# A change to a kernel

A Trainium2 kernel in raw Bass for eight cores. Each change is traced through the code before it is run; then its result is given, and at the end why.

## The inputs

The reference program's inputs, by name, type and shape, before any split over the cores:

~~~text
L0_attn_u: float32 [2, 1024, 128]
L0_attn_in_proj_w: float32 [776, 128]
L0_attn_conv1d_w: float32 [512, 1, 7]
L0_attn_conv1d_b: float32 [512]
L0_attn_dt_bias: float32 [4]
L0_attn_A_log: float32 [4]
L0_attn_D_w: float32 [4, 256]
L0_attn_D_b: float32 [4]
L0_attn_rms_w: float32 [256]
L0_attn_outproj_w: float32 [128, 256]
L0_ffn_ln1_w: float32 [4, 128]
L0_ffn_ln2_w: float32 [4, 128]
L0_ffn_wq: float32 [4, 128, 1024]
L0_ffn_wk: float32 [4, 128, 256]
L0_ffn_wv: float32 [4, 128, 256]
L0_ffn_wo: float32 [4, 1024, 128]
L0_ffn_wr: float32 [4, 128, 8]
L0_ffn_wg: float32 [4, 8, 128, 256]
L0_ffn_wu: float32 [4, 8, 128, 256]
L0_ffn_wd: float32 [4, 8, 256, 128]
~~~

## The kernel

This version passes the check below. Parts that the changes do not touch are left out, as marked.

~~~python
from contextlib import ExitStack
import numpy as np
import concourse.bass as bass
from concourse import mybir
F32 = mybir.dt.float32
F32R = mybir.dt.float32r
BF16 = mybir.dt.bfloat16
U32 = mybir.dt.uint32
ALU = mybir.AluOpType
ACT = mybir.ActivationFunctionType
AX = mybir.AxisListType
CORES = 8
P = 128
BATCH, SEQ, DM = 2, 1024, 128
SHARE = CORES // BATCH
OWN = SEQ // SHARE
OT = OWN // P
NT = SEQ // P
CW = 512
NCH = SEQ // CW
CT = CW // P
SH, SP, SN = 4, 64, 64
DI = SH * SP
TAPS = 7
PAD = TAPS // 2
CONV_ORDER = [0, 3, 1, 2]
CONV_PE = [3, 2]
RMS_EPS = 1e-5
NCHUNK = NT
NV = 2 * NCHUNK
LAYERS, NH, NKV, HD, FF, NE = 4, 16, 4, 64, 256, 8
LAST = LAYERS - 1
REP = NH // NKV
QW = REP * HD
WQKV = QW + P
WLAY = 2 + NE + NKV * HD
THETA, EPS = 10000.0, 1e-5
CLIP = 100.0
ROT = HD // 2
R_PROB, R_STAGE = 4, 3
LAG_RECIP, LAG_T, LAG_SPREAD, LAG_PV, LAG_O, LAG_DOWN = 1, 3, 3, 5, 6, 2
QUADS = [
    (0, 1), (0, 3), (0, 2), (0, 0), (1, 3), (1, 1), (1, 0), (1, 2), (2, 0), (2, 3), (2, 1), (2, 2), (3, 2), (3, 3),
    (3, 0), (3, 1), (0, 5), (0, 6), (0, 4), (0, 7), (1, 7), (1, 4), (1, 6), (1, 5), (2, 7), (2, 6), (2, 5), (2, 4),
    (3, 7), (3, 6), (3, 5), (3, 4),
]
QUADS_LAST = [(0, 0), (1, 0), (0, 1), (1, 1), (2, 0), (2, 1), (3, 1), (3, 0)]
FIRST_HALVES = 2
OWN_QUERIES = {3: (0, 1), 4: (0,), 5: (1,)}
QUERY_SLOTS = 3
BLOCKS = list(dict.fromkeys((g, qt // CT) for g, qt in QUADS))
QKV_GROUPS = [(l, g) for l in range(LAST) for g, _ in BLOCKS] + [(LAST, g) for g in range(NKV)]
START = 71
GAP_LAST, GAP_HALVES, GAP_MOE = 12, 13, 16
POSITIONS = {
    ("qk_split", 0): -65, ("qk_split", 1): -40, ("norm", 0, 0): -14, ("tr", 0, 0): -12,
    ("qk", 0, 0, 0): (-11, 2, 3, 4), ("qk", 0, 2, 0): (-9, 2, 3, 4),
    ("qk", 1, 0, 0): (-8, 2, 5, 6), ("qk", 0, 1, 0): (-6, 2, 3, 4), ("qk_split", 2): -5,
    ("qk", 1, 1, 0): (-4, 2, 4, 5), ("qk", 1, 2, 0): (-2, 2, 3, 4), ("v", 0): 0, ("qk_split", 3): 1,
    ("v", 1): 1, ("norm", 0, 1): 6, ("qk", 2, 0, 0): (6, 5, 8, 9), ("tr", 0, 1): 10,
    ("qk", 2, 1, 0): (15, 2, 8, 9), ("qk", 2, 2, 0): (17, 1, 7, 10), ("qk_split", 4): 22,
    ("wo", 0, 0): 23, ("qk", 3, 0, 0): (26, 4, 9, 10), ("qk", 3, 1, 0): (29, 2, 10, 11),
    ("qk", 3, 2, 0): (34, 2, 8, 9), ("qk_split", 5): 38, ("wo", 1, 0): 38,
    ("qk", 0, 0, 1): (41, 1, 8, 9), ("v", 2): 43, ("qk", 0, 1, 1): (46, 2, 8, 9),
    ("qk", 0, 2, 1): (48, 3, 11, 12), ("v", 3): 51, ("wo", 2, 0): 55, ("qk_split", 6): 57,
    ("qk", 1, 0, 1): (59, 3, 7, 8), ("qk", 1, 1, 1): (63, 2, 4, 5), ("qk", 1, 2, 1): (66, 2, 4, 5),
    ("qk", 2, 0, 1): (69, 3, 4, 6), ("wo", 3, 0): 71, ("norm", 1, 0): 74, ("qk_split", 7): 75,
    ("tr", 1, 0): 76, ("qk", 2, 1, 1): (78, 1, 4, 5), ("rt", 0): 81, ("qk", 2, 2, 1): (82, 1, 5, 6),
    ("wo", 0, 1): 86, ("qk", 3, 0, 1): (95, 1, 4, 5), ("qk", 3, 2, 1): (98, 1, 5, 6),
    ("qk", 3, 1, 1): (99, 1, 4, 5), ("wo", 1, 1): 103, ("gu_split", 0): 108, ("wo", 2, 1): 122,
    ("gu_split", 1): 123, ("wo", 3, 1): 135, ("norm", 1, 1): 136, ("tr", 1, 1): 139, ("rt", 1): 141,
}
POSITIONS_LAST = {
    ("qk_split", 0): -62, ("qk_split", 1): -60, ("norm", 0, 0): -25, ("tr", 0, 0): -22,
    ("qk", 1, 0, 0): (-21, 1, 5, 8), ("qk", 0, 0, 0): (-16, 3, 5, 7), ("selh", 0): -14,
    ("qk", 0, 4, 0): (-12, 2, 4, 5), ("v", 0): -11, ("v", 1): -10, ("selx", 0): -9, ("norm", 0, 1): -8,
    ("qk", 1, 4, 0): (-8, 2, 5, 7), ("tr", 0, 1): -6, ("selh", 1): -4, ("qk", 0, 5, 0): (-3, 2, 4, 5),
    ("v", 2): -2, ("qk", 0, 0, 1): (0, 2, 5, 6), ("qk_split", 2): 3, ("selx", 1): 3,
    ("qk", 1, 0, 1): (4, 1, 4, 7), ("qk", 1, 5, 0): (7, 1, 4, 6), ("qk_split", 3): 8, ("v", 3): 11,
    ("qk", 2, 0, 0): (19, 2, 5, 6), ("qk", 2, 3, 0): (21, 2, 5, 6), ("qk", 3, 0, 0): (23, 2, 3, 4),
    ("qk", 2, 0, 1): (26, 2, 4, 5), ("qk", 3, 3, 0): (28, 1, 3, 4), ("gu_split", 0): 30,
    ("qk", 3, 0, 1): (31, 2, 4, 5), ("wo", 1, 0): 34, ("wo", 0, 0): 36, ("gu_split", 1): 37, ("wo", 2, 0): 47,
    ("wo", 3, 0): 49, ("norm", 1, 0): 50, ("tr", 1, 0): 54, ("rt", 0): 58,
}
POSITIONS_FIRST = {
    ("qk_split", 0): -57, ("norm", 0, 0): -30, ("x1", 1): -26, ("tr", 0, 0): -20,
    ("qk", 0, 0, 0): (-13, 2, 5, 6), ("qk_split", 1): -13, ("qk", 0, 2, 0): (-10, 1, 2, 6),
    ("qk", 0, 1, 0): (-9, 3, 4, 5), ("v", 1): -8, ("qk", 1, 1, 0): (-1, 3, 5, 6), ("qk_split", 2): 0,
    ("qk", 1, 0, 0): (2, 1, 5, 6), ("v", 0): 3, ("qk", 1, 2, 0): (5, 2, 3, 6), ("x1", 0): 6,
    ("qk", 2, 0, 0): (7, 1, 7, 9), ("qk", 2, 1, 0): (15, 1, 7, 8), ("qk", 2, 2, 0): (18, 3, 6, 9),
    ("qk_split", 3): 19, ("qk_split", 4): 20,
}
def make_schedule():
    slots, lags, first = [], {}, []
    def put(main=None):
        slots.append({"main": main, "side": None, "norm": None, "qk_split": None, "gu_split": None})
    for _ in range(START):
        put()
    for l in range(LAYERS):
        if l == LAST:
            for _ in range(GAP_LAST):
                put()
        first.append(len(slots))
        for n, (g, qt) in enumerate(QUADS_LAST if l == LAST else QUADS):
            if l == LAST and n == FIRST_HALVES:
                for _ in range(GAP_HALVES):
                    put()
            nk = (qt + 1) * CT if l == LAST else qt + 1
            for p in range(REP // 2):
                for hh in range(2):
# ... lines 111 to 120 left out
    for _ in range(10):
        put()
    def stand(k, field, what):
        assert slots[k][field] is None, (k, field, slots[k][field], what)
        slots[k][field] = what
# ... lines 126 to 142 left out
SLOTS, LAGS = make_schedule()
NS = len(SLOTS)
def numbered(what):
    found = [(k, what(s)) for k, s in enumerate(SLOTS) if what(s) is not None]
    return {thing: n for n, (_, thing) in enumerate(found)}, [k for k, _ in found]
def of_kind(field, kind):
    return lambda s: s[field] if s[field] and s[field][0] == kind else None
UNIT, UNIT_SLOT = numbered(of_kind("main", "unit"))
GU, GU_SLOT = numbered(of_kind("main", "gu"))
SIDE, SIDE_SLOT = numbered(lambda s: s["side"])
ITEM, ITEM_SLOT = numbered(of_kind("side", "qk"))
WO, WO_SLOT = numbered(of_kind("side", "wo"))
ROUTER, ROUTER_SLOT = numbered(of_kind("side", "rt"))
VALUES, _ = numbered(of_kind("side", "v"))
NORM, NORM_SLOT = numbered(lambda s: s["norm"])
GU_SPLIT, GU_SPLIT_SLOT = numbered(lambda s: s["gu_split"])
QK_SPLIT, QK_SPLIT_SLOT = numbered(lambda s: s["qk_split"])
UNITS, GUS, ITEMS = list(UNIT), list(GU), list(ITEM)
CHUNKS = [(n, part) for n, u in enumerate(UNITS) for part in range(2 if u[6] > CT else 1)]
CHUNK = {c: n for n, c in enumerate(CHUNKS)}
def last_chunk(n):
    return CHUNK.get((n, 1), CHUNK[n, 0])
def place_scores():
    used, places = [-1] * 4, []
    for n, u in enumerate(UNITS):
        sets = [(b,) for b in range(4)] if u[6] <= CT else [(0, 1), (2, 3)]
        banks = min(sets, key=lambda bs: (max(used[b] for b in bs), bs))
        places.append((banks[0], max(used[b] for b in banks)))
        for b in banks:
            used[b] = n
    return places
SCORES = place_scores()
def first_unit(l):
    return sum(u[1] < l for u in UNITS)
def first_gu(l):
    return sum(m[1] < l for m in GUS)
def out_of(n):
    _, l, g, qt, *_ = UNITS[n]
    return WO["wo", l, g, qt // CT if l < LAST else 0]
def tail(events, at, lag):
    return events[at - lag] if 0 <= at - lag < NS else None
def main_at(k, kind):
    m = SLOTS[k]["main"] if 0 <= k < NS else None
    return m if m and m[0] == kind else None
def side_at(k):
    return SLOTS[k]["side"] if 0 <= k < NS else None
def norm_at(k):
    return SLOTS[k]["norm"] if 0 <= k < NS else None
def items_at(k, stage):
    return [ev for ev in ITEMS if ITEM_SLOT[ITEM[ev]] + LAGS[ev][stage] == k]
def tiles_of(l, w, c):
    return OT if l == LAST and w == 1 else CT
def expert_width(l):
    return OWN if l == LAST else CW
def own_cols(what):
    halves = OWN_QUERIES[what]
    return slice(halves[0] * P, (halves[-1] + 1) * P)
def item_width(what):
    return 2 * P * len(OWN_QUERIES[what]) if what in OWN_QUERIES else CW
def query_slot(l, g, c):
    return g % 2 if l == LAST else (l * len(BLOCKS) + BLOCKS.index((g, c))) % QUERY_SLOTS
def qkv_of(ev):
    _, l, g, _, c = ev
    return l * len(BLOCKS) + (g if l == LAST else BLOCKS.index((g, c)))
def block_of(n):
    _, l, g, qt, *_ = UNITS[n]
    return ((l, g) if l == LAST else (l, BLOCKS.index((g, qt // CT)))), query_slot(l, g, qt // CT)
def scores_before(ev):
    _, l, g, what, c = ev
    if what == 0:
        done = [n for n, u in enumerate(UNITS) if u[1] < l and u[2] == g]
    else:
        block = (l, g) if l == LAST else (l, BLOCKS.index((g, c)))
        done = [n for n in range(len(UNITS)) if block_of(n)[0] < block and block_of(n)[1] == query_slot(l, g, c)]
    return done[-1] + 1 if done else 0
def build(nc, u_tok, u_feat, w_in, conv_w, w_scan_out, rope, rope_own, mask_own, select_own, w_attn, w_o, w_layer,
          w_gate_up, w_down, out):
    with ExitStack() as ctx:
        def sb(name, shape, dt=F32):
            return ctx.enter_context(nc.sbuf_tensor(name, shape, dt))
        def sem(name):
            return ctx.enter_context(nc.semaphore(name))
# ... lines 225 to 232 left out
        sin_t = sb("sin_t", [P, SEQ])
        cos_own = sb("cos_own", [P, OWN])
        sin_own = sb("sin_own", [P, OWN])
        own_T = sb("own_T", [P, OWN])
        select = sb("select", [P, CT, P])
        mask_b = sb("mask_b", [P, CW], BF16)
# ... lines 239 to 242 left out
        wo = sb("wo", [P, 2, 2, DM])
# ... lines 244 to 246 left out
        qs = sb("qs", [P, QUERY_SLOTS, REP, CW], F32R)
# ... lines 248 to 263 left out
        R_ROW = 32
# ... lines 265 to 276 left out
        ARENA = 23040
        arena = sb("arena", [P, ARENA])
        at = [0]
# ... lines 280 to 296 left out
        o_t = cut(2, 2, CW)
# ... lines 298 to 300 left out
        SCAN_END = at[0]
# ... lines 302 to 306 left out
        SEQP = SEQ + 2 * PAD
# ... lines 308 to 357 left out
        ps_s = ctx.enter_context(nc.psum_tensor("ps_s", [P, 2, 2 * CW], F32))
        ps_t = ctx.enter_context(nc.psum_tensor("ps_t", [P, 2, CW], F32))
        ps_o = ctx.enter_context(nc.psum_tensor("ps_o", [P, 2, CW], F32))
        def bank(i):
            if i < 4:
                return ps_s[:, i // 2, (i % 2) * CW:(i % 2 + 1) * CW]
            return (ps_t if i < 6 else ps_o)[:, i % 2, :]
        side_bank = bank(7)
        def head_rows(j):
            return ps_o[:, 0, j % 2 * 2 * P:(j % 2 + 1) * 2 * P].rearrange("p (a n) -> p a n", a=2)
        ps_scores = ps_s[:, :, :].rearrange("p a b -> p (a b)")
        def scores_of(n, lo, hi):
            return ps_scores[:, SCORES[n][0] * CW + lo:SCORES[n][0] * CW + hi]
# ... lines 371 to 432 left out
        s_side = sem("s_side")
# ... lines 434 to 474 left out
        block = ctx.enter_context(nc.Block())
        def scan_unit(v):
            c, d = v // 2, v % 2
            return c, d, c if d == 0 else NT - 1 - c
        def c_cols(t, d):
            return c_pad[:, d, t * P + 2 * d:t * P + 2 * d + P]
        def tiles_done(p):
            return slice(CT - 1 - p, CT + 1 + p, 2 * p + 1)
        conv_dve = [(0, 0, CW), (0, CW, CW), (1, 0, CW), (1, CW, CW), (2, 0, CW), (2, 3 * OWN, OWN)]
        conv_pe = [(3, 0, CW), (3, CW, CW), (2, CW, OWN)]
        unt_banks, so_banks = (3, 0, 1, 0), (2, 3, 2, 3)
        def heads(v):
            return v.rearrange("p (h e) -> p h e", h=SH)
        def item_of(buffer, ev):
            _, _, _, what, _ = ev
            place = buffer[:, ITEM[ev] % 2, 0:item_width(what)]
            return place.rearrange("p (a n) -> p a n", a=2) if what in OWN_QUERIES else place
        def item_table(ev, own, full):
            _, _, _, what, c = ev
            if what in OWN_QUERIES:
                return own[:, own_cols(what)].unsqueeze(1).to_broadcast([P, 2, item_width(what) // 2])
            return full[:, c * CW:(c + 1) * CW]
        def times_cosine(engine, ev):
            return engine.tensor_tensor(item_of(ra, ev), item_of(q_sb, ev), item_table(ev, cos_own, cos_t), ALU.mult)
        def times_sine(engine, ev):
            return engine.tensor_tensor(item_of(rb, ev), item_of(rb, ev), item_table(ev, sin_own, sin_t), ALU.mult)
        def high_parts(ev):
            _, l, g, what, c = ev
            b = query_slot(l, g, c)
            if what == 0:
                return [(k_hi[:, g, c * CW:(c + 1) * CW], lambda v: v)]
            top, bottom = slice(0, HD), slice(HD, P)
            if what not in OWN_QUERIES:
                return [(qs[rows, b, 2 * (what - 1) + h, :], lambda v, rows=rows: v[rows])
                        for h, rows in enumerate((top, bottom))]
            return [(qs[rows, b, 2 * pair + h, own_cols(what)], lambda v, rows=rows, pair=pair: v[rows, pair, :])
                    for h, rows in enumerate((top, bottom)) for pair in range(2)]
        def stream(l, w):
            return x_own if (l, w) == (LAST, 1) else x
        def clips_before(l, w, c):
            return NORM[l, w, c] - NCH
        N_RV = 13
        N_VAR = NT
        @block.sync
        def _(sp):
            sp.dma_start(wsm[:, 0:4 * P], w_in[:, 0:4 * P]).then_inc(s_in, 16)
# ... lines 521 to 530 left out
            sp.dma_start(sin_own[:, :], rope_own[1]).then_inc(s_own, 16)
            for n, part in enumerate(mask_parts):
                sp.dma_start(part, mask_own[:, n * OWN:(n + 1) * OWN]).then_inc(s_own, 16)
            def load_qkv(i):
                l, g = QKV_GROUPS[i]
                sp.dma_start(wqkv[:, i % 2, :], w_attn[l * NKV + g]).then_inc(s_wqkv[i % 2], 16)
            def load_wo(n):
                _, l, g, _ = list(WO)[n]
                sp.dma_start(wo[:, n % 2, :, :], w_o[l * NKV + g]).then_inc(s_wo[n % 2], 16)
            def load_layer(l):
                sp.dma_start(wlay[:, l % 2, :], w_layer[l]).then_inc(s_wl[l % 2], 16)
            def load_expert(j):
                sp.dma_start(w_stage[:, j % R_STAGE, :], w_gate_up[j // (NCH * NE) * NE + j % NE])\
                    .then_inc(s_we[j % R_STAGE], 16)
            def load_down(l):
                sp.dma_start(wd[:, :, :], w_down[l]).then_inc(s_wd, 16)
# ... lines 547 to 554 left out
            for k in range(NS):
                ev = side_at(k - 1)
                if ev and ev[0] == "qk":
                    i, w = ITEM[ev], item_width(ev[3])
                    sp.wait_ge(s_sf, SIDE[ev] + 1)
                    for n in range(P // ROT):
                        to, fr = slice(n * ROT, (n + 1) * ROT), slice((n ^ 1) * ROT, ((n ^ 1) + 1) * ROT)
# ... lines 562 to 567 left out
                if ev and ev[0] == "wo" and WO[ev] + 2 < len(WO):
                    sp.wait_ge(s_side, SIDE[ev] + 1)
                    load_wo(WO[ev] + 2)
                if ev and ev[0] == "rt" and ev[2] == NCH - 1 and ev[1] + 2 < LAYERS:
                    sp.wait_ge(s_side, SIDE[ev] + 1)
                    load_layer(ev[1] + 2)
                j = SLOTS[k]["gu_split"]
# ... lines 575 to 588 left out
            def fill(ap, value):
                steps[0] += 1
                pool.memset(ap, value).then_inc(s_cstep, 1)
            def keep(ap, pattern, base, ch, fill_value):
                pool.affine_select(out=ap, in_=ap, compare_op=ALU.is_ge, fill=fill_value, base=base,
                                   pattern=pattern, channel_multiplier=ch).then_inc(s_const, 1)
# ... lines 595 to 620 left out
            def root(n, tiles=slice(0, NT)):
                pool.wait_ge(s_var, n + 1)
                pool.tensor_tensor(rstd[:, tiles], var[:, tiles], neg_half[:, tiles], ALU.pow).then_inc(s_pow, 1)
# ... lines 624 to 654 left out
            def add_expert(m):
                _, l, c, e, _ = GUS[m]
                yi, dst, tiles = m // 2, stream(l, 1), slice(c * CT, c * CT + tiles_of(l, 1, c))
                pool.wait_ge(s_yw, yi + 1)
                if e:
                    pool.wait_ge(s_ya, yi)
                else:
                    pool.wait_ge(s_clip, clips_before(l, 1, c) + 1)
                pool.tensor_tensor(dst[:, tiles, :], dst[:, tiles, :], y_sb[:, yi % 2, 0:tiles_of(l, 1, c), :], ALU.add)\
                    .then_inc(s_ya, 1)
# ... lines 665 to 673 left out
        def _(act):
# ... lines 675 to 687 left out
            def silu(part):
# ... lines 689 to 700 left out
                else:
                    act.wait_ge(s_conv, conv_dve.index(part) + 1)
                    ins = act.activation(xbT[:, j, cols], xbT[:, j, cols], ACT.Silu)
                ins.then_inc(s_silu, 1)
# ... lines 705 to 730 left out
            def skip(t):
                for h in range(SH):
                    ins = act.activation(y[:, t, h * SP:(h + 1) * SP], xb[:, t, h * SP:(h + 1) * SP], ACT.Copy,
                                         scale=d_t[:, t, h:h + 1])
                ins.then_inc(s_yi, 1)
            def tile_squares(p):
                act.wait_ge(s_yr, NT + 2 * p + 2)
                for t in range(NT)[tiles_done(p)]:
                    ins = act.activation(squares[:, t, :], y[:, t, :], ACT.Square, accum_out=ssq[:, t:t + 1])
                ins.then_inc(s_ssq, 1)
# ... lines 741 to 763 left out
            def side_out(ev):
                kind, i = ev[0], SIDE[ev]
                if kind in ("tr", "selh", "x1", "selx", "v", "qk"):
                    act.wait_ge(s_side, i + 1)
                if kind == "tr":
                    _, l, w, c = ev
# ... lines 770 to 787 left out
                if kind == "v":
                    act.activation(v_all[:, 2 * ev[2]:2 * ev[2] + 2, :],
                                   side_bank.rearrange("p (t n) -> p t n", t=2), ACT.Copy).then_inc(s_sf, 1)
                if kind == "qk":
                    n = ITEM[ev]
                    if n >= 2:
                        act.wait_ge(s_rs, n - 1)
                    w = item_width(ev[3])
                    act.activation(q_sb[:, n % 2, 0:w], side_bank[:, 0:w], ACT.Copy).then_inc(s_sf, 1)
            def high(ev):
                act.wait_ge(s_rs, ITEM[ev] + 1)
                if scores_before(ev):
                    act.wait_ge(s_s, scores_before(ev))
                for out_piece, piece in high_parts(ev):
                    ins = act.activation(out_piece, piece(item_of(ra, ev)), ACT.Copy)
                ins.then_inc(s_hi, 1)
            def transposed_out(n):
                quad, p, hh, nk = n // 4 % 2, UNITS[n][4], UNITS[n][5], UNITS[n][6]
                for part in range(2 if nk > CT else 1):
                    ch = CHUNK[n, part]
                    k0, k1 = part * CT, min(nk, part * CT + CT)
                    act.wait_ge(s_t, ch + 1)
                    if n // 4 >= 2:
                        act.wait_ge(s_pv, n // 4 - 1)
                    act.activation(prob_t[:, quad, p, hh, k0:k1, :],
                                   ps_t[:, ch % 2, 0:(k1 - k0) * P].rearrange("p (k n) -> p k n", n=P),
                                   ACT.Copy).then_inc(s_ev, 1)
            def spread_out(j):
                act.wait_ge(s_rt, j + 1)
                if j >= 2:
                    act.wait_ge(s_oe, j - 1)
                act.activation(r_out[:, j % 2, :, :], head_rows(j), ACT.Copy).then_inc(s_rw, 1)
# ... lines 820 to 833 left out
            def gate(m):
                _, l, c, e, fh = GUS[m]
                n = expert_width(l)
                act.wait_ge(s_gu, m + 1)
                if m >= 2:
                    act.wait_ge(s_a, m - 1)
                if m < first_gu(l) + 2:
                    act.wait_ge(s_t, last_chunk(first_unit(l + 1) - R_PROB) + 1)
                act.activation(sg[:, m % 2, 0:n], bank(m % 2 * 2)[:, 0:n], ACT.Silu).then_inc(s_sg, 1)
            def weigh_expert(m):
                _, l, c, e, _ = GUS[m]
                yi = m // 2
                act.wait_ge(s_dn, yi + 1)
                act.wait_ge(s_rv, (ROUTER["rt", l, c] + 1) * N_RV)
                if yi >= 2:
                    act.wait_ge(s_ya, yi - 1)
# ... lines 850 to 855 left out
            def router_exp(ev):
                _, l, c = ev
                tiles = slice(c * CT, c * CT + tiles_of(l, 1, c))
                act.wait_ge(s_rv, ROUTER[ev] * N_RV + 1)
                act.activation(pe_[:, tiles, :], pe_[:, tiles, :], ACT.Exp).then_inc(s_re, 1)
            def qk_high(i):
                act.wait_ge(s_wqkv[i % 2], 16 * (i // 2 + 1))
                done = [ev for ev in ITEMS if qkv_of(ev) == i - 2]
                if done:
                    act.wait_ge(s_side, SIDE[done[-1]] + 1)
                act.activation(wqk_hi[:, i % 2, 0:QW], wqkv[:, i % 2, 0:QW], ACT.Copy)
                act.activation(wqk_hi[:, i % 2, QW:], wqkv[:, i % 2, QW:], ACT.Copy, scale=HD ** -0.5).then_inc(s_qhi, 1)
            def expert_high(j):
                act.wait_ge(s_we[j % R_STAGE], 16 * (j // R_STAGE + 1))
                if j >= 2:
                    act.wait_ge(s_gu, 2 * (j - 1))
                act.activation(wg_hi[:, j % 2, :], w_stage[:, j % R_STAGE, :], ACT.Copy).then_inc(s_ghi, 1)
# ... lines 873 to 901 left out
        def _(dve):
            vs = [0]
            def step(ins):
                vs[0] += 1
                ins.then_inc(s_vs, 1)
                dve.wait_ge(s_vs, vs[0])
# ... lines 908 to 910 left out
            def convolve(*parts):
                for j, _, _ in parts:
                    dve.wait_ge(s_pje, CONV_ORDER.index(j) * NCH + NCH)
                for k in range(TAPS):
                    for j, col, n in parts:
# ... lines 916 to 968 left out
            def own_products(v):
                return bank(4 + v % 2).rearrange("p (a q e) -> p a q e", a=2, q=4)[:, :, 0:4:3, :]
            def by_pairs(ap):
                return ap.rearrange("p (a b e) -> p a b e", a=2, b=2)
# ... lines 973 to 998 left out
            def tile_variances(p):
                dve.wait_ge(s_ssq, p + 1)
                dve.tensor_scalar(var[:, tiles_done(p)], ssq[:, tiles_done(p)], 1.0 / DI, RMS_EPS, ALU.mult, ALU.add)\
                    .then_inc(s_var, 1)
            def gated(p):
                dve.wait_ge(s_pow, p + 1)
                dve.wait_ge(s_zs, NT // 2)
                for t in range(NT)[tiles_done(p)]:
                    ins = dve.scalar_tensor_tensor(out=y[:, t, :], in0=y[:, t, :], scalar=rstd[:, t:t + 1],
                                                   in1=gates[:, t, :], op0=ALU.mult, op1=ALU.mult)
                ins.then_inc(s_un, 1)
# ... lines 1010 to 1033 left out
            def moments(src, tiles):
                for t in range(NT)[tiles]:
                    step(dve.bn_stats(bn[:, t % 2, :], src[:, t, :]))
                    step(dve.bn_aggr(mean_var[:, t, :], bn[:, t % 2, :]))
                dve.tensor_scalar(var[:, tiles], mean_var[:, tiles, 1], EPS, None, ALU.add).then_inc(s_var, 1)
            def normalise(src, t):
                return dve.tensor_scalar(src[:, t, :], src[:, t, :], mean_var[:, t, 0:1], rstd[:, t:t + 1],
                                         ALU.subtract, ALU.mult)
# ... lines 1042 to 1056 left out
            def clip(src, tiles):
                clips[0] += 1
                dve.tensor_scalar(src[:, tiles, :], src[:, tiles, :], -CLIP, CLIP, ALU.max, ALU.min)\
                    .then_inc(s_clip, 1)
                dve.wait_ge(s_clip, clips[0])
            def norm_squares(l, w, c):
                src, n, q = stream(l, w), tiles_of(l, w, c), NORM[l, w, c]
                tiles = slice(c * CT, c * CT + n)
                if w:
                    dve.wait_ge(s_sf, SIDE["wo", l, NKV - 1, c] + 1)
                elif l:
                    dve.wait_ge(s_ya, GU["gu", l - 1, c, NE - 1, 1] // 2 + 1)
                if l or w:
                    clip(src, tiles)
                if q >= 1:
                    before = [i for ev, i in SIDE.items() if ev[0] in ("tr", "selh") and SIDE_SLOT[i] < NORM_SLOT[q]]
                    dve.wait_ge(s_side, before[-1] + 1)
                for t in range(n):
                    ins = dve.tensor_tensor_reduce(out=hn[:, t, :], in0=src[:, c * CT + t, :], in1=src[:, c * CT + t, :],
# ... lines 1076 to 1080 left out
            def norm_scale(l, w, c):
                src, n, q = stream(l, w), tiles_of(l, w, c), NORM[l, w, c]
                tiles = slice(c * CT, c * CT + n)
                dve.wait_ge(s_pow, N_VAR + q + 1)
                dve.tensor_tensor(hn[:, 0:n, :], src[:, tiles, :],
                                  rstd[:, tiles].unsqueeze(2).to_broadcast([P, n, DM]), ALU.mult).then_inc(s_hn, 1)
            def side_add(ev):
                _, l, g, c = ev
                dst, n = stream(l, 1), tiles_of(l, 1, c)
                dve.wait_ge(s_side, SIDE[ev] + 1)
                tiles = slice(c * CT, c * CT + n)
                dve.tensor_tensor(dst[:, tiles, :], side_bank[:, 0:n * P].rearrange("p (t d) -> p t d", t=n),
                                  dst[:, tiles, :], ALU.add).then_inc(s_sf, 1)
            def norm_low(ev):
                kind, i = ev[0], SIDE[ev]
                dve.wait_ge(s_sf, i + 1)
                if kind == "tr":
                    _, l, w, c = ev
                    cols = slice(c * CW, c * CW + tiles_of(l, w, c) * P)
                    dve.tensor_tensor(h_lo[:, cols], hT[:, cols], h_hi[:, cols].bitcast(F32), ALU.subtract)\
                        .then_inc(s_hl, 1)
                else:
                    cols = slice(ev[1] * P, (ev[1] + 1) * P)
                    dve.tensor_tensor(own_lo[:, cols], own_T[:, cols], own_hi[:, cols].bitcast(F32), ALU.subtract)\
                        .then_inc(s_ol, 1)
            def multiply(ev):
                i = ITEM[ev]
                dve.wait_ge(s_sf, SIDE[ev] + 1)
                if i >= 2:
                    dve.wait_ge(s_lo, i - 1)
                times_cosine(dve, ev).then_inc(s_rc, 1)
            def rotate(ev):
                i = ITEM[ev]
                dve.wait_ge(s_swap[i % 2], 64 * (i // 2 + 1))
                times_sine(dve, ev).then_inc(s_rp, 1)
                dve.wait_ge(s_rc, i + 1)
                dve.wait_ge(s_rp, i + 1)
                dve.tensor_tensor(item_of(ra, ev), item_of(ra, ev), item_of(rb, ev), ALU.add).then_inc(s_rs, 1)
            def low(ev):
                _, l, g, what, c = ev
                cols, b = slice(c * CW, (c + 1) * CW), query_slot(l, g, c)
                dve.wait_ge(s_hi, ITEM[ev] + 1)
                if what == 0:
                    ins = dve.tensor_tensor(k_lo[:, g, cols], item_of(ra, ev), k_hi[:, g, cols].bitcast(F32), ALU.subtract)
                else:
                    for p in range(2) if what in OWN_QUERIES else (what - 1,):
                        src = item_of(ra, ev)[:, p, :] if what in OWN_QUERIES else item_of(ra, ev)
                        dst = own_cols(what) if what in OWN_QUERIES else slice(0, CW)
                        for h in range(2):
                            own, other = slice(h * HD, (h + 1) * HD), slice((1 - h) * HD, (2 - h) * HD)
                            ins = dve.tensor_tensor(qs[other, b, 2 * p + h, dst], src[own],
                                                    qs[own, b, 2 * p + h, dst].bitcast(F32), ALU.subtract)
                ins.then_inc(s_lo, 1)
            def maximum(n):
                dve.wait_ge(s_s, n + 1)
                dve.tensor_reduce(negmax[:, n % R_ROW:n % R_ROW + 1], scores_of(n, 0, UNITS[n][6] * P), AX.X, ALU.max,
                                  negate=True).then_inc(s_m, 1)
            def row_recips(j):
                dve.wait_ge(s_e, 4 * j + 4)
                col = 4 * j % R_ROW
                if j >= 1:
                    dve.wait_ge(s_rt, j)
                dve.reciprocal(rrow[:, 0:4], rowsum[:, col:col + 4]).then_inc(s_r, 1)
                dve.wait_ge(s_r, j + 1)
                dve.tensor_copy(r_wide[:, :].rearrange("p (h d) -> p h d", d=HD),
                                rrow[:, 0:4].unsqueeze(2).to_broadcast([P, 4, HD])).then_inc(s_w, 1)
            def quad_out(n):
                j = n // 4
                ring, col = out_of(n) % 2, UNITS[n][3] % CT * P
                dve.wait_ge(s_rw, j + 1)
                dve.wait_ge(s_pv, j + 1)
                if out_of(n) >= 2:
                    dve.wait_ge(s_side, SIDE[list(WO)[out_of(n) - 2]] + 1)
                dve.tensor_tensor(o_t[:, ring, :, col:col + P],
                                  head_rows(j), r_out[:, j % 2, :, :], ALU.mult).then_inc(s_oe, 1)
            def half(m):
                _, l, c, e, fh = GUS[m]
                n, yi = expert_width(l), m // 2
                dve.wait_ge(s_sg, m + 1)
                if yi >= 2:
                    dve.wait_ge(s_dn, yi - 1)
                if m < first_gu(l) + 4:
                    dve.wait_ge(s_t, last_chunk(first_unit(l + 1) - R_PROB + 1 + yi % 2) + 1)
                dve.tensor_tensor(a_t[:, yi % 2, fh, 0:n], sg[:, m % 2, 0:n], bank(m % 2 * 2 + 1)[:, 0:n], ALU.mult)\
                    .then_inc(s_a, 1)
            def router_first(ev):
                _, l, c = ev
                n = tiles_of(l, 1, c)
                tiles, i = slice(c * CT, c * CT + n), ROUTER[ev]
                logits = side_bank[:, 0:n * NE].rearrange("p (t e) -> p t e", e=NE)
                dve.wait_ge(s_side, SIDE[ev] + 1)
                dve.tensor_reduce(r1[:, tiles], logits, AX.X, ALU.max).then_inc(s_rmax, 1)
                dve.wait_ge(s_rmax, i + 1)
                dve.tensor_tensor(pe_[:, tiles, :], logits, r1[:, tiles].unsqueeze(2).to_broadcast([P, n, NE]),
                                  ALU.subtract).then_inc(s_rv, 1)
                dve.wait_ge(s_rv, i * N_RV + 1)
                dve.sem_inc(s_sf, 1)
# ... lines 1178 to 1182 left out
                def rstep(ins, alone=False):
                    rv[0] += 1
                    ins.then_inc(s_rv, 1)
                    dve.wait_ge(s_rv, i * N_RV + rv[0])
                    if alone:
                        dve.sem_inc(s_alone, 1)
                def wide(ap, m):
                    return ap.unsqueeze(2).to_broadcast([P, n, m])
# ... lines 1191 to 1214 left out
            def qk_low(i):
                dve.wait_ge(s_qhi, i + 1)
                dve.tensor_tensor(wqk_lo[:, i % 2, 0:QW], wqkv[:, i % 2, 0:QW], wqk_hi[:, i % 2, 0:QW].bitcast(F32),
                                  ALU.subtract)
                dve.scalar_tensor_tensor(out=wqk_lo[:, i % 2, QW:], in0=wqkv[:, i % 2, QW:], scalar=HD ** -0.5,
                                         in1=wqk_hi[:, i % 2, QW:].bitcast(F32), op0=ALU.mult, op1=ALU.subtract)\
                    .then_inc(s_qlo, 1)
            def expert_low(j):
                dve.wait_ge(s_ghi, j + 1)
                dve.tensor_tensor(wg_lo[:, j % 2, :], w_stage[:, j % R_STAGE, :], wg_hi[:, j % 2, :].bitcast(F32),
                                  ALU.subtract).then_inc(s_glo, 1)
            for k in range(NS):
# ... lines 1227 to 1259 left out
                if SLOTS[k]["qk_split"] is not None:
                    qk_low(SLOTS[k]["qk_split"])
            dve.wait_ge(s_ya, len(GUS) // 2)
            clip(x_own, slice(0, OT))
            step(dve.tensor_tensor(x_own[:, :, :], x_own[:, :, :], x1_own[:, :, :], ALU.add))
            moments(x_own, slice(0, OT))
            dve.wait_ge(s_pow, N_VAR + len(NORM) + 1)
            for t in range(OT):
                normalise(x_own, t).then_inc(s_fin, 1)
        @block.tensor
        def _(pe):
# ... lines 1271 to 1292 left out
            def convolve(i):
                j, col, n = conv_pe[i]
                for k in range(TAPS):
                    ins = pe.matmul(bank(4 + i)[:, 0:n], diag[j][:, k, :], proj[:, j, col + k:col + k + n],
                                    start=(k == 0), stop=(k == TAPS - 1))
                ins.then_inc(s_cpe, 1)
# ... lines 1299 to 1323 left out
            ins.then_inc(s_dd, 1)
            pe.wait_ge(s_silu, len(conv_dve) + len(conv_pe))
            pe.wait_ge(s_zs, NT // 2)
            pe.wait_ge(s_rlo, 1)
# ... lines 1328 to 1337 left out
            def decays(v):
                c, d, t = scan_unit(v)
                if v >= 2:
                    pe.wait_ge(s_dec, v - 1)
                    pe.wait_ge(s_mix, v - 1)
                pe.matmul(bank(v % 2), unit_rows[:, v:v + 1].to_broadcast([P, P]),
                          cum_heads.rearrange("p h t -> p (h t)"), start=True, stop=False)
                pe.matmul(bank(v % 2), ident_b[:, :], order_b[:, d, :].unsqueeze(1).to_broadcast([P, SH, P]),
                          start=False, stop=True)
                pe.matmul(bank(2 + v % 2)[:, 0:P], xbT[:, 2, t * P:(t + 1) * P], c_cols(t, d),
                          start=True, stop=True).then_inc(s_eg, 1)
# ... lines 1349 to 1374 left out
            def transpose_gated(p):
                pe.wait_ge(s_un, p + 1)
                if p >= 2:
                    pe.wait_ge(s_une, p - 1)
                for k, t in enumerate(range(NT)[tiles_done(p)]):
                    for j in range(2):
                        ins = pe.transpose(bank(unt_banks[p])[:, (k * 2 + j) * P:(k * 2 + j + 1) * P],
                                           y[:, t, j * P:(j + 1) * P], ident[:, :])
                ins.then_inc(s_unt, 1)
            for p in range(NT // 2 + 1):
                if p < NT // 2:
                    transpose_gated(p)
                if p >= 1:
# ... lines 1388 to 1394 left out
                    ins.then_inc(s_so, 1)
            def split_product(dst, w_hi, w_lo, hi, lo):
                pe.matmul(dst, w_hi, hi, start=True, stop=False)
                pe.matmul(dst, w_hi, lo, start=False, stop=False)
                return pe.matmul(dst, w_lo, hi, start=False, stop=True)
            def fill_side(ev):
# ... lines 1401 to 1417 left out
                if kind == "v":
                    _, l, i2 = ev
                    pe.wait_ge(s_hh, NORM[l, 0, i2 * 2 // CT] + 1)
                    for k in range(2):
                        t = 2 * i2 + k
                        ins = pe.matmul(side_bank[:, k * 256:(k + 1) * 256], hT[:, t * P:(t + 1) * P],
                                        wlay[:, l % 2, 2 + NE:WLAY], start=True, stop=True)
                if kind == "qk":
                    _, l, g, what, c = ev
                    b = qkv_of(ev) % 2
                    pe.wait_ge(s_qlo, qkv_of(ev) + 1)
                    if what in OWN_QUERIES:
                        cols, n = own_cols(what), item_width(what) // 2
                        pe.wait_ge(s_ol, cols.stop // P)
                        for p in range(2):
                            ins = split_product(side_bank[:, p * n:(p + 1) * n], wqk_hi[:, b, p * P:(p + 1) * P],
                                                wqk_lo[:, b, p * P:(p + 1) * P], own_hi[:, cols], own_lo[:, cols])
                    else:
                        pe.wait_ge(s_hl, NORM[l, 0, c] + 1)
                        col = QW if what == 0 else (what - 1) * P
                        cols = slice(c * CW, (c + 1) * CW)
                        ins = split_product(side_bank, wqk_hi[:, b, col:col + P], wqk_lo[:, b, col:col + P],
                                            h_hi[:, cols], h_lo[:, cols])
                if kind == "wo":
                    _, l, g, c = ev
                    n = WO[ev]
                    pe.wait_ge(s_wo[n % 2], 16 * (n // 2 + 1))
                    pe.wait_ge(s_oe, max(m for m in range(len(UNITS)) if out_of(m) == n) // 4 + 1)
                    for t in range(tiles_of(l, 1, c)):
                        for p in range(2):
                            ins = pe.matmul(side_bank[:, t * P:(t + 1) * P], o_t[:, n % 2, p, t * P:(t + 1) * P],
                                            wo[:, n % 2, p, :], start=(p == 0), stop=(p == 1))
                if kind == "rt":
                    _, l, c = ev
                    pe.wait_ge(s_hh, NORM[l, 1, c] + 1)
                    for t in range(tiles_of(l, 1, c)):
                        col = (c * CT + t) * P
                        ins = pe.matmul(side_bank[:, t * NE:(t + 1) * NE], hT[:, col:col + P],
                                        wlay[:, l % 2, 2:2 + NE], start=True, stop=True)
                ins.then_inc(s_side, 1)
            def scores(n):
                _, l, g, qt, p, hh, nk = UNITS[n]
                c = qt // CT if l < LAST else 0
                if l < LAST:
                    need = [ITEM["qk", l, g, 0, c], ITEM["qk", l, g, 1 + p, c]]
                else:
                    need = [ITEM["qk", l, g, 0, qt]] + [
                        ITEM["qk", l, g, what, 0] for what, halves in OWN_QUERIES.items()
                        if qt in halves and ("qk", l, g, what, 0) in ITEM]
                assert all(ITEM_SLOT[i] + LAGS[ITEMS[i]][2] < UNIT_SLOT[n] for i in need), (UNITS[n], need)
                pe.wait_ge(s_lo, max(need) + 1)
                before = SCORES[n][1]
                if before >= 0:
                    pe.wait_ge(s_e, before + 1)
                if l > 0 and before < first_unit(l):
                    pe.wait_ge(s_a, first_gu(l) - (SCORES[n][0] < 2 and nk <= CT))
                if l == LAST:
                    pe.wait_ge(s_mask, 1)
                q = qs[:, query_slot(l, g, c), 2 * p + hh, qt % CT * P:(qt % CT + 1) * P]
                for k0 in range(0, nk, CT):
                    w = max(min(nk - k0, CT), 2) * P
                    dst = scores_of(n, k0 * P, k0 * P + w)
                    pe.matmul(dst, q, k_hi[:, g, k0 * P:k0 * P + w], start=True, stop=False)
                    last = k0 + CT >= nk
                    ins = pe.matmul(dst, q, k_lo[:, g, k0 * P:k0 * P + w], start=False, stop=not last)
                    if last:
                        cols, mask = ((k0 * P, k0 * P + w), mask_b)
                        if l < LAST:
                            cols, mask = (qt * P, (qt + 1) * P), causal_b
                        ins = pe.matmul(scores_of(n, *cols), ident_b[:, :], mask[:, :], start=False, stop=True)
                ins.then_inc(s_s, 1)
            def transposes(n):
                l, nk = UNITS[n][1], UNITS[n][6]
                pe.wait_ge(s_e, n + 1)
                for part in range(2 if nk > CT else 1):
# ... lines 1493 to 1495 left out
                    if l > 0 and ch < CHUNK[first_unit(l), 0] + 2:
                        pe.wait_ge(s_yw, first_gu(l) // 2)
                    for k in range(part * CT, min(nk, part * CT + CT)):
                        ins = pe.transpose(ps_t[:, ch % 2, k % CT * P:(k % CT + 1) * P],
                                           prob[:, n % R_PROB, k * P:(k + 1) * P], ident[:, :])
                    ins.then_inc(s_t, 1)
            def spread(j):
                pe.wait_ge(s_w, j + 1)
                if j >= 1:
                    pe.wait_ge(s_oe, j)
                for p in range(2):
                    ins = pe.transpose(head_rows(j)[:, p, :], r_wide[:, p * P:(p + 1) * P],
                                       ident[:, :])
                ins.then_inc(s_rt, 1)
            def times_values(n):
# ... lines 1511 to 1513 left out
                pe.wait_ge(s_rw, j + 1)
                pe.wait_ge(s_sf, SIDE["v", l, (nk - 1) // 2] + 1)
                for kt in range(nk):
                    for hh in range(2):
# ... lines 1518 to 1573 left out
def layouts(a, core):
# ... lines 1575 to 1585 left out
    rms = a["L0_attn_rms_w"].reshape(2, P).T
    def rows(v):
        return np.broadcast_to(v[None], (P, v.size))
    small = np.concatenate([cw, cb, rms, rows(a["L0_attn_dt_bias"]), rows(a["L0_attn_dt_bias"]),
                            rows(a["L0_attn_A_log"]), rows(a["L0_attn_A_log"]), rows(a["L0_attn_D_b"]),
                            np.tile(np.eye(SH, dtype=np.float32), (P // SH, 1)),
                            np.tile(np.repeat(np.eye(NV, dtype=np.float32), SH, axis=0), (2, 1))], axis=1)
# ... lines 1593 to 1618 left out
def kernel(**inputs):
    import concourse.bacc as bacc
    from concourse.bass_utils import run_bass_kernel_spmd
    a = {k: np.asarray(v) for k, v in inputs.items()}
    maps = [{n: np.ascontiguousarray(v) for n, v in layouts(a, core).items()} for core in range(CORES)]
    nc = bacc.Bacc("TRN2", target_bir_lowering=False, num_devices=CORES)
    aps = {n: nc.dram_tensor(n, v.shape, F32, kind="ExternalInput").ap() for n, v in maps[0].items()}
    out = nc.dram_tensor("out", (P, OT, DM), F32, kind="ExternalOutput").ap()
    build(nc, out=out, **aps)
    r = run_bass_kernel_spmd(nc, maps, core_ids=list(range(CORES)))
    each = np.stack([r.results[core]["out"] for core in range(CORES)]).reshape(BATCH, SHARE, P, OT, DM)
    return each.transpose(0, 3, 2, 1, 4).reshape(BATCH, SEQ, DM)
~~~

## The check

Each version is built for the chip and then run in the instruction-level simulator with its race detector on. The run must end, and the outputs must be finite and agree with the reference within bounds. A version can fail by a data race, a semaphore race, a deadlock, NaN or inf, wrong values, a read of memory that it has not written, or a refusal by the build. The simulator fills memory that was never written with NaN and refuses most reads of bytes that still belong to an earlier tile.

## Change 1, to the kernel above

~~~diff
--- before.py
+++ after.py
@@ -44,14 +44,14 @@
     (3, 0), (3, 1), (0, 5), (0, 6), (0, 4), (0, 7), (1, 7), (1, 4), (1, 6), (1, 5), (2, 7), (2, 6), (2, 5), (2, 4),
     (3, 7), (3, 6), (3, 5), (3, 4),
 ]
-QUADS_LAST = [(0, 0), (1, 0), (0, 1), (1, 1), (2, 0), (2, 1), (3, 1), (3, 0)]
-FIRST_HALVES = 2
+QUADS_LAST = [(0, 0), (1, 0), (2, 0), (3, 0), (0, 1), (1, 1), (2, 1), (3, 1)]
+FIRST_HALVES = 4
 OWN_QUERIES = {3: (0, 1), 4: (0,), 5: (1,)}
 QUERY_SLOTS = 3
 BLOCKS = list(dict.fromkeys((g, qt // CT) for g, qt in QUADS))
 QKV_GROUPS = [(l, g) for l in range(LAST) for g, _ in BLOCKS] + [(LAST, g) for g in range(NKV)]
 START = 71
-GAP_LAST, GAP_HALVES, GAP_MOE = 12, 13, 16
+GAP_LAST, GAP_HALVES, GAP_MOE = 12, 5, 16
 POSITIONS = {
     ("qk_split", 0): -65, ("qk_split", 1): -40, ("norm", 0, 0): -14, ("tr", 0, 0): -12,
     ("qk", 0, 0, 0): (-11, 2, 3, 4), ("qk", 0, 2, 0): (-9, 2, 3, 4),
@@ -75,12 +75,12 @@
     ("qk", 1, 0, 0): (-21, 1, 5, 8), ("qk", 0, 0, 0): (-16, 3, 5, 7), ("selh", 0): -14,
     ("qk", 0, 4, 0): (-12, 2, 4, 5), ("v", 0): -11, ("v", 1): -10, ("selx", 0): -9, ("norm", 0, 1): -8,
     ("qk", 1, 4, 0): (-8, 2, 5, 7), ("tr", 0, 1): -6, ("selh", 1): -4, ("qk", 0, 5, 0): (-3, 2, 4, 5),
-    ("v", 2): -2, ("qk", 0, 0, 1): (0, 2, 5, 6), ("qk_split", 2): 3, ("selx", 1): 3,
-    ("qk", 1, 0, 1): (4, 1, 4, 7), ("qk", 1, 5, 0): (7, 1, 4, 6), ("qk_split", 3): 8, ("v", 3): 11,
-    ("qk", 2, 0, 0): (19, 2, 5, 6), ("qk", 2, 3, 0): (21, 2, 5, 6), ("qk", 3, 0, 0): (23, 2, 3, 4),
-    ("qk", 2, 0, 1): (26, 2, 4, 5), ("qk", 3, 3, 0): (28, 1, 3, 4), ("gu_split", 0): 30,
-    ("qk", 3, 0, 1): (31, 2, 4, 5), ("wo", 1, 0): 34, ("wo", 0, 0): 36, ("gu_split", 1): 37, ("wo", 2, 0): 47,
-    ("wo", 3, 0): 49, ("norm", 1, 0): 50, ("tr", 1, 0): 54, ("rt", 0): 58,
+    ("v", 2): -2, ("qk", 0, 0, 1): (0, 2, 5, 6), ("qk_split", 2): 0, ("qk", 2, 0, 0): (1, 2, 4, 5),
+    ("qk", 2, 3, 0): (3, 3, 4, 4), ("qk", 1, 5, 0): (4, 2, 4, 5), ("qk", 1, 0, 1): (6, 1, 3, 4), ("qk_split", 3): 6,
+    ("qk", 3, 0, 0): (7, 2, 3, 3), ("qk", 3, 3, 0): (8, 2, 3, 3), ("selx", 1): 11, ("v", 3): 12,
+    ("qk", 2, 0, 1): (14, 2, 4, 5), ("qk", 3, 0, 1): (16, 2, 4, 5), ("gu_split", 0): 20,
+    ("gu_split", 1): 30, ("wo", 0, 0): 32, ("wo", 1, 0): 36, ("wo", 2, 0): 40,
+    ("wo", 3, 0): 44, ("norm", 1, 0): 45, ("tr", 1, 0): 47, ("rt", 0): 50,
 }
 POSITIONS_FIRST = {
     ("qk_split", 0): -57, ("norm", 0, 0): -30, ("x1", 1): -26, ("tr", 0, 0): -20,
@@ -179,6 +179,9 @@
 def out_of(n):
     _, l, g, qt, *_ = UNITS[n]
     return WO["wo", l, g, qt // CT if l < LAST else 0]
+def out_place(n):
+    _, l, g, qt, *_ = UNITS[n]
+    return (g % 2, own_half(g) + qt * P) if l == LAST else (out_of(n) % 2, qt % CT * P)
 def tail(events, at, lag):
     return events[at - lag] if 0 <= at - lag < NS else None
 def main_at(k, kind):
@@ -194,9 +197,11 @@
     return OT if l == LAST and w == 1 else CT
 def expert_width(l):
     return OWN if l == LAST else CW
-def own_cols(what):
+def own_cols(what, at=0):
     halves = OWN_QUERIES[what]
-    return slice(halves[0] * P, (halves[-1] + 1) * P)
+    return slice(at + halves[0] * P, at + (halves[-1] + 1) * P)
+def own_half(g):
+    return g // 2 * OWN
 def item_width(what):
     return 2 * P * len(OWN_QUERIES[what]) if what in OWN_QUERIES else CW
 def query_slot(l, g, c):
@@ -211,8 +216,10 @@
     _, l, g, what, c = ev
     if what == 0:
         done = [n for n, u in enumerate(UNITS) if u[1] < l and u[2] == g]
+    elif l == LAST:
+        done = [n for n, u in enumerate(UNITS) if u[1] < l]
     else:
-        block = (l, g) if l == LAST else (l, BLOCKS.index((g, c)))
+        block = (l, BLOCKS.index((g, c)))
         done = [n for n in range(len(UNITS)) if block_of(n)[0] < block and block_of(n)[1] == query_slot(l, g, c)]
     return done[-1] + 1 if done else 0
 def build(nc, u_tok, u_feat, w_in, conv_w, w_scan_out, rope, rope_own, mask_own, select_own, w_attn, w_o, w_layer,
@@ -507,7 +514,7 @@
             if what not in OWN_QUERIES:
                 return [(qs[rows, b, 2 * (what - 1) + h, :], lambda v, rows=rows: v[rows])
                         for h, rows in enumerate((top, bottom))]
-            return [(qs[rows, b, 2 * pair + h, own_cols(what)], lambda v, rows=rows, pair=pair: v[rows, pair, :])
+            return [(qs[rows, b, 2 * pair + h, own_cols(what, own_half(g))], lambda v, rows=rows, pair=pair: v[rows, pair, :])
                     for h, rows in enumerate((top, bottom)) for pair in range(2)]
         def stream(l, w):
             return x_own if (l, w) == (LAST, 1) else x
@@ -1125,7 +1132,7 @@
                 else:
                     for p in range(2) if what in OWN_QUERIES else (what - 1,):
                         src = item_of(ra, ev)[:, p, :] if what in OWN_QUERIES else item_of(ra, ev)
-                        dst = own_cols(what) if what in OWN_QUERIES else slice(0, CW)
+                        dst = own_cols(what, own_half(g)) if what in OWN_QUERIES else slice(0, CW)
                         for h in range(2):
                             own, other = slice(h * HD, (h + 1) * HD), slice((1 - h) * HD, (2 - h) * HD)
                             ins = dve.tensor_tensor(qs[other, b, 2 * p + h, dst], src[own],
@@ -1146,11 +1153,11 @@
                                 rrow[:, 0:4].unsqueeze(2).to_broadcast([P, 4, HD])).then_inc(s_w, 1)
             def quad_out(n):
                 j = n // 4
-                ring, col = out_of(n) % 2, UNITS[n][3] % CT * P
+                ring, col = out_place(n)
                 dve.wait_ge(s_rw, j + 1)
                 dve.wait_ge(s_pv, j + 1)
                 if out_of(n) >= 2:
-                    dve.wait_ge(s_side, SIDE[list(WO)[out_of(n) - 2]] + 1)
+                    dve.wait_ge(s_side, SIDE[list(WO)[min(out_of(n) - 2, len(WO) - NKV - 1)]] + 1)
                 dve.tensor_tensor(o_t[:, ring, :, col:col + P],
                                   head_rows(j), r_out[:, j % 2, :, :], ALU.mult).then_inc(s_oe, 1)
             def half(m):
@@ -1443,9 +1450,11 @@
                     n = WO[ev]
                     pe.wait_ge(s_wo[n % 2], 16 * (n // 2 + 1))
                     pe.wait_ge(s_oe, max(m for m in range(len(UNITS)) if out_of(m) == n) // 4 + 1)
+                    ring, at = (g % 2, own_half(g)) if l == LAST else (n % 2, 0)
                     for t in range(tiles_of(l, 1, c)):
                         for p in range(2):
-                            ins = pe.matmul(side_bank[:, t * P:(t + 1) * P], o_t[:, n % 2, p, t * P:(t + 1) * P],
+                            ins = pe.matmul(side_bank[:, t * P:(t + 1) * P],
+                                            o_t[:, ring, p, at + t * P:at + (t + 1) * P],
                                             wo[:, n % 2, p, :], start=(p == 0), stop=(p == 1))
                 if kind == "rt":
                     _, l, c = ev
@@ -1473,7 +1482,8 @@
                     pe.wait_ge(s_a, first_gu(l) - (SCORES[n][0] < 2 and nk <= CT))
                 if l == LAST:
                     pe.wait_ge(s_mask, 1)
-                q = qs[:, query_slot(l, g, c), 2 * p + hh, qt % CT * P:(qt % CT + 1) * P]
+                col = own_half(g) + qt * P if l == LAST else qt % CT * P
+                q = qs[:, query_slot(l, g, c), 2 * p + hh, col:col + P]
                 for k0 in range(0, nk, CT):
                     w = max(min(nk - k0, CT), 2) * P
                     dst = scores_of(n, k0 * P, k0 * P + w)
~~~

### Trace

1. Hunks in order.
 - `QUADS_LAST`, `FIRST_HALVES` 2→4, `GAP_HALVES` 13→5: the last layer runs four first halves, a gap, then four second halves.
 - `POSITIONS_LAST`: side, norm and split slots and item lags change.
 - `out_place`: new (ring, column) in `o_t`.
 - `own_cols(what, at=0)`, `own_half(g)`: column offset 0 or 256.
 - `scores_before`: last-layer queries wait for all earlier-layer units.
 - `high_parts`, `low`: `qs` columns shifted by `own_half(g)`.
 - `quad_out`: new place, and the `s_side` wait is capped.
 - `fill_side` "wo": reads `o_t` at the new place.
 - `scores`: reads `qs` at the new column.

2. Unit slots. Each quad has 4 units (2 pairs × 2 halves), taken as one slot each from the printed loop heads; lines 111 to 120 are left out. First halves: g0 0–3, g1 4–7, g2 8–11, g3 12–15. Gap 16–20. Second halves: g0 21–24, g1 25–28, g2 29–32, g3 33–36. Side slots (0, 1, 3, 4, 6, 7, 8, 11, 12, 14, 16, 32, 36, 40, 44, 47, 50) are distinct, and so are the splits at 0 and 6.

3. Does the assertion in `scores` hold? Rotate/high/low slots per item, in order:
 - (1,0,0) −20/−16/−13; (0,0,0) −13/−11/−9; (0,4,0) −10/−8/−7
 - (1,4,0) −6/−3/−1; (0,5,0) −1/1/2; (0,0,1) 2/5/6
 - (2,0,0) 3/5/6; (2,3,0) 6/7/7; (1,5,0) 6/8/9
 - (1,0,1) 7/9/10; (3,0,0) 9/10/10; (3,3,0) 10/11/11
 - (2,0,1) 16/18/19; (3,0,1) 18/20/21

 g2 at 8 needs low 7 < 8. g3 at 12 needs low 11 < 12. g0's second half at 21 needs 6, g1's at 25 needs 10, g2's at 29 needs 19, g3's at 33 needs 21. All hold. Every stage is non-decreasing in item order, so counts such as `s_lo >= max(need) + 1` name the right items. Ties are resolved by `items_at`, which walks `ITEMS` in order.

4. `ra` ring of two: `multiply` waits `dve.wait_ge(s_lo, i - 1)`, and VectorE itself performs that low. Could VectorE wait for its own later instruction? Each item is compared with the low of the item two before:
 - (2,3,0) rotates at 6, needs the low of (0,0,1) at 6.
 - (1,5,0) rotates at 6, needs (2,0,0) at 6.
 - (1,0,1) rotates at 7, needs (2,3,0) at 7.
 - (3,0,0): 9 against 9. (3,3,0): 10 against 10.

 Where `multiply` is called is left out. The passing `POSITIONS` has (1,1,0) at −4 with rotate −2 while low of (1,0,0) is at −2, so a fixed multiply at slot+1 would already have hung there. Multiply must therefore come no earlier than that low, in a tie as well. The new ties match this arrangement.

5. New form: high and low in one slot (lags `3, 4, 4` and `2, 3, 3`). Every old tuple has low after high. Chain for (2,3,0): VectorE rotate in slot 6 → `s_rs` → ScalarE high in slot 7 → `s_hi` → VectorE low in slot 7. It would close a cycle only if ScalarE, before its high in slot 7, waits for something VectorE does after its low in slot 7. Both loop bodies (873–901, 1227–1259) are left out, so the printed lines show no cycle. This remains a risk.

6. `q_sb`: ScalarE waits `s_rs >= n - 1`. Item (1,0,1) at 6 needs the rotate of (2,3,0) at slot 6. That rotate needs lows of slot 6, whose highs are at 5, and a swap queued in slot 4. None comes from ScalarE's slot 6. For (3,0,0) at 7 the rotate is at 6; for (3,3,0) at 8 it is at 7.

7. Weight splits. `qk_high(i)` for group 2 is at slot 0, and its last old reader is (0,0,1), also at slot 0: `act.wait_ge(s_side, SIDE[done[-1]] + 1)`. The next fill, (2,0,0) at slot 1, waits `s_qlo`, given by `qk_low` at the end of VectorE's slot 0. Group 3: split at 6, last old reader (1,0,1) at 6, first new reader (3,0,0) at 7. Forward order only. Neither buffer is overwritten before its reader, because the `s_side` wait covers all earlier side work.

8. `qs` storage is 512 columns per slot. Slot 0 holds g0 at 0:256 and g2 at 256:512; slot 1 holds g1 and g3 likewise. `what` 4 at g0 writes 0:128, 5 writes 128:256; 3 at g2 writes 256:512, two pairs of 256 each, matching `item_width // 2`. `scores` reads `own_half(g) + qt * P`: for g3, qt 1 this is 384:512, written by (3,3,0). So g2's writes cannot hit g0's pending second half. Against older layers, `done` lists every unit with `u[1] < l`; `high` waits `s_s` for them, and `low` follows `s_hi`. Those units precede in TensorE order, ahead of the layer-2 experts, so the stronger wait cannot hang.

9. `o_t`: `WO` has 24 entries before the last layer, then 24–27 for g0–g3. The cap is 28 − 4 − 1 = 23. g0 waits entry 22, the last user of ring 0; g1 waits 23 for ring 1; g2 and g3 also wait 23, and since `s_side` counts in order that covers 22. Is the dropped wait of g2 on g0's "wo" needed? g2 writes 256:512 and g0 is read at 0:256, so the bytes are disjoint. The matmul slice for g2 is 256 + t·128, t = 0, 1, ending at 512. Its wait on `s_oe` takes the highest unit of the group, quad 4 + g of this layer, hence both halves.

10. "wo" slots: the second half of g0 ends at 24, its quad_out is at 30 by `LAG_O`, wo at 32. Others: 34→36, 38→40, 42→44. The weight buffer `n % 2` is reloaded after entry n − 2 by the unchanged load. `norm` at 45 follows wo 44 as 50 followed 49, and waits for the last add by `SIDE["wo", l, NKV - 1, c]`; g3 is indeed the last wo.

11. Remaining side work. `v` 3 at 12 precedes the values of slot 21 onward, which wait on `s_sf`. `selx` 1 at 11 precedes wo at 32, which adds into `x_own`. `tr` two slots after `norm` occurs in passing code (−14, −12). The router at 50 stands three slots before the experts at 53, as 58 stood before 61. Score banks come from `place_scores`, recomputed; a bank pair waits `s_e` for its later earlier user. No operand dtype changes, and the changed matmul operands stay 128 columns.

12. Weighing. No overwritten byte, mismatched count or missing write was found. The riskiest new access is g2's query write into slot 0 while g0's second half is unread; `own_half(g)` in both writer and `scores` closes it. The only open doubt is a hang from same-slot high and low in unseen loop order. The forecast is a pass.

Verdict before the run: it passes the check (chance of passing: 80 in 100).

### Result

The version passed the check.

## Why change 1 passed

A near version deadlocked:

~~~text
DeadlockException: Deadlock detected!
simulate(): machine quiescent with 9 timeline(s) still parked — deadlock:
  Core 0: DVE waits for an instruction of its own.
  Core 0: DVE is stuck at I-10185 (TensorTensor, kernel.py:505): s_lo (Sem186) is 77 and must be >= 78. DVE I-10199 (TensorTensor, kernel.py:1131) would add 1, but comes 8 instructions after this wait, on the same engine; 8 more instructions would add to it.
  Core 0: ACT is stuck at I-5945 (Activation, kernel.py:803): s_rs (Sem184) is 78 and must be >= 79. DVE I-10190 (TensorTensor, kernel.py:1125) would add 1, but comes 3 instructions after I-10185, where DVE is stuck; 7 more instructions would add to it.
[cut]
~~~

From that version to this one:

~~~diff
--- before.py
+++ after.py
@@ -76,7 +76,7 @@
     ("qk", 0, 4, 0): (-12, 2, 4, 5), ("v", 0): -11, ("v", 1): -10, ("selx", 0): -9, ("norm", 0, 1): -8,
     ("qk", 1, 4, 0): (-8, 2, 5, 7), ("tr", 0, 1): -6, ("selh", 1): -4, ("qk", 0, 5, 0): (-3, 2, 4, 5),
-    ("v", 2): -2, ("qk", 0, 0, 1): (0, 2, 5, 6), ("qk_split", 2): 1, ("qk", 2, 0, 0): (2, 2, 4, 5),
-    ("qk", 2, 3, 0): (3, 2, 3, 4), ("qk", 1, 5, 0): (5, 1, 4, 5), ("qk", 1, 0, 1): (6, 2, 4, 5), ("qk_split", 3): 7,
-    ("qk", 3, 0, 0): (8, 1, 2, 3), ("qk", 3, 3, 0): (9, 1, 2, 2), ("selx", 1): 11, ("v", 3): 12,
+    ("v", 2): -2, ("qk", 0, 0, 1): (0, 2, 5, 6), ("qk_split", 2): 0, ("qk", 2, 0, 0): (1, 2, 4, 5),
+    ("qk", 2, 3, 0): (3, 3, 4, 4), ("qk", 1, 5, 0): (4, 2, 4, 5), ("qk", 1, 0, 1): (6, 1, 3, 4), ("qk_split", 3): 6,
+    ("qk", 3, 0, 0): (7, 2, 3, 3), ("qk", 3, 3, 0): (8, 2, 3, 3), ("selx", 1): 11, ("v", 3): 12,
     ("qk", 2, 0, 1): (14, 2, 4, 5), ("qk", 3, 0, 1): (16, 2, 4, 5), ("gu_split", 0): 20,
     ("gu_split", 1): 30, ("wo", 0, 0): 32, ("wo", 1, 0): 36, ("wo", 2, 0): 40,
~~~

The most fragile place is the two-deep ring shared by the last layer's query and key items. `multiply` runs `dve.wait_ge(s_lo, i - 1)`, and VectorE itself supplies that count in `low`, so the low of item i - 2 must come earlier in VectorE's own program. This rule comes from the code, and the message confirms it.

Each earlier layer has 24 items, so the last layer starts at 72. The stuck wait, `s_lo` >= 78, gives i = 79, which is ("qk", 2, 3, 0). It needs the low of item 77, ("qk", 0, 0, 1), in slot 0 + 6 = 6. In the near version `(3, 2, 3, 4)` put the multiply in slot 5, so VectorE waited for its own later I-10199. ScalarE's wait for `s_rs` >= 79, the rotate of item 78, followed from that.

Here `(3, 3, 4, 4)` moves the multiply to slot 6, a tie. Four later items were retimed too: their multiplies fall in slots 6, 7, 9 and 10, each equal to the low it needs. The loop body that orders a slot is left out, but the passing `POSITIONS` already ties ("qk", 1, 1, 0) with ("qk", 1, 0, 0) at -2. Three of the near version's later items, at 6 against 7, 9 against 10 and 10 against 11, would have broken the same rule; not run.

On a chip. No chip run of this version is shown, and a pass in the simulator leaves that open.

The trace in hindsight. The forecast was right. Step 4 decided it: its five comparisons recount correctly, and it inferred from the passing table that a tie is allowed.

Step 3's "Rotate/high/low slots" is likely false: the first number places the multiply. In the near run the rotate of item 78 comes after the multiply of item 79. With the first numbers as rotate slots, it would lie in slot 4, before slot 5. Step 6's "the rotate of (2,3,0) at slot 6" does not follow from the first number; the rotate comes after that item's multiply, and its exact slot is left out. The rotate slots step 6 gives for (3,0,0) and (3,3,0) and step 4's "rotates at" carry the same wrong label. Read as multiply slots, step 4's comparisons stand.

Steps 4 and 5 rested partly on unseen loop bodies. The pass settles step 5's doubt about high and low in one slot, for the simulator.

To carry over. When a hand-written schedule is compressed and an engine waits on a count it raises itself, compare the slot of each wait with the slot of the increment it needs, item by item, and check in passing entries whether a tie is allowed.
